# Layer norm, multiplicatively masked attention and top-2 expert mixture with residual

A Trainium2 kernel in raw Bass, and a series of changes to it. Each change is traced through the code, then its result is given.

The kernel walks eight batches of 512 tokens, each as four tiles of 128 rows, with one instruction stream per engine and hand-placed semaphores between the streams. TensorE does the transposes, the attention products, the expert products and the value sums, with a five-bank PSUM ring, two score banks and one transpose bank; most wide products use F32R high and low parts. VectorE does statistics, gates, softmax maxima and final sums, ScalarE does normalisation, exponentials and PSUM copies, and GpSimd forms the inverse deviation, adds the experts and builds the rows of a closing bias matmul. That matmul adds the expert biases and the share of the masked-out tiles, which have score zero and still count in the softmax. Semaphore targets scale with the batch index, and `Chain` makes an engine wait for its own previous step.

## The reference

~~~python
import numpy as np
import jax
import jax.numpy as jnp
def _softmax(x, axis=-1):
    return jax.nn.softmax(x, axis=axis)
def _gelu(x):
    return jax.nn.gelu(x, approximate=True)
def _silu(x):
    return jax.nn.silu(x)
def _sigmoid(x):
    return jax.nn.sigmoid(x)
def _layernorm(x, axis=-1, eps=1e-05):
    m = jnp.mean(x, axis=axis, keepdims=True)
    v = jnp.var(x, axis=axis, keepdims=True)
    return (x - m) / jnp.sqrt(v + eps)
def _scatter_add(tgt, idx, src, axis=0):
    return tgt.at[idx].add(src)
def _segment_sum(src, seg, n):
    return jax.ops.segment_sum(src, seg, n)
kernel_name = 'mk_prb_d1_jaxref_r8_b9cc6a'
def setup_inputs(seed: int=0):
    np.random.seed(seed)
    _w = jnp.asarray
    def _L0_attn_setup():
        import jax, jax.numpy as jnp
        import numpy as np
        DIN = 128
        DOUT = 128
        key = jax.random.key(seed)
        kx, kq, kk, kv = jax.random.split(key, 4)
        B, T = (4, 256)
        x = jax.random.normal(kx, (B, T, DIN), dtype=jnp.float32)
        s = 1.0 / np.sqrt(DIN)
        Wq = jax.random.uniform(kq, (DOUT, DIN), minval=-s, maxval=s, dtype=jnp.float32)
        Wk = jax.random.uniform(kk, (DOUT, DIN), minval=-s, maxval=s, dtype=jnp.float32)
        Wv = jax.random.uniform(kv, (DOUT, DIN), minval=-s, maxval=s, dtype=jnp.float32)
        return {'x': x, 'Wq': Wq, 'Wk': Wk, 'Wv': Wv}
    _L0_attn_in = _L0_attn_setup()
    def _L0_ffn_setup():
        import jax, jax.numpy as jnp
        import numpy as np
        key = jax.random.key(seed)
        k1, k2, k3 = jax.random.split(key, 3)
        B, S, D, E, H = (4, 256, 128, 8, 128)
        x = jax.random.normal(k1, (B, S, D), dtype=jnp.float32)
        Wg = jax.random.normal(k2, (D, E), dtype=jnp.float32) / np.sqrt(D)
        We = jax.random.normal(k3, (E, D, H), dtype=jnp.float32) / np.sqrt(D)
        be = jnp.zeros((E, H), dtype=jnp.float32)
        return {'x': x, 'Wg': Wg, 'We': We, 'be': be}
    _L0_ffn_in = _L0_ffn_setup()
    _d = {'L0_attn_x': _L0_attn_in['x'], 'L0_attn_Wq': _L0_attn_in['Wq'], 'L0_attn_Wk': _L0_attn_in['Wk'], 'L0_attn_Wv': _L0_attn_in['Wv'], 'L0_ffn_Wg': _L0_ffn_in['Wg'], 'L0_ffn_We': _L0_ffn_in['We'], 'L0_ffn_be': _L0_ffn_in['be']}
    _x0 = _d['L0_attn_x']
    _d['L0_attn_x'] = jax.random.normal(jax.random.fold_in(jax.random.key(seed), 1), (8, 512, 128), dtype=_x0.dtype)
    del _x0
    return _d
def reference(L0_attn_x, L0_attn_Wq, L0_attn_Wk, L0_attn_Wv, L0_ffn_Wg, L0_ffn_We, L0_ffn_be):
    def _L0_attn_ref(x, Wq, Wk, Wv):
        import jax, jax.numpy as jnp
        import numpy as np
        DIN = 128
        DOUT = 128
        B, T, _ = x.shape
        q = jnp.einsum('btd,ed->bte', x, Wq)
        k = jnp.einsum('btd,ed->bte', x, Wk)
        v = jnp.einsum('btd,ed->bte', x, Wv)
        attn = jnp.einsum('bqe,bke->bqk', q, k)
        mask = jnp.tril(jnp.ones((T, T), dtype=attn.dtype))
        attn = attn * mask
        attn = jax.nn.softmax(attn / jnp.sqrt(jnp.asarray(T, attn.dtype)), axis=-1)
        return jnp.einsum('bqk,bke->bqe', attn, v)
    def _L0_ffn_ref(x, Wg, We, be):
        import jax, jax.numpy as jnp
        import numpy as np
        B, S, D = x.shape
        E = Wg.shape[1]
        T = B * S
        xf = x.reshape(T, D)
        gates = jax.nn.softmax(xf @ Wg, axis=-1)
        top_g, top_i = jax.lax.top_k(gates, 2)
        top_g = top_g / jnp.sum(top_g, axis=-1, keepdims=True)
        tok = jnp.arange(T)
        dispatch = jnp.zeros((E, T), dtype=gates.dtype)
        for i in range(2):
            dispatch = dispatch.at[top_i[:, i], tok].add(top_g[:, i])
        y = jnp.einsum('td,edh->eth', xf, We) + be[:, None, :]
        out = jnp.einsum('et,eth->th', dispatch, y)
        return out.reshape(B, S, -1)
    x = L0_attn_x
    xn = _layernorm(x, axis=-1)
    x = x + _L0_attn_ref(xn, L0_attn_Wq, L0_attn_Wk, L0_attn_Wv) + _L0_ffn_ref(xn, L0_ffn_Wg, L0_ffn_We, L0_ffn_be)
    return x
_drawn_inputs = setup_inputs
def setup_inputs(seed=0):
    import zlib
    import numpy as np
    out = dict(_drawn_inputs(seed))
    spreads = {'L0_ffn_be': (0.0, 0.1)}
    factors = {'L0_attn_Wq': 8.0, 'L0_attn_Wk': 8.0, 'L0_attn_Wv': 2.834}
    for name, (base, spread) in spreads.items():
        noise = np.random.default_rng([zlib.crc32(name.encode()), seed]).standard_normal(out[name].shape)
        drawn = base * np.exp(spread * noise) if base else spread * noise
        out[name] = jnp.asarray(drawn.astype(out[name].dtype))
    for name, factor in factors.items():
        out[name] = (out[name] * factor).astype(out[name].dtype)
    return out
~~~

## The kernel

This version passes the check below.

~~~python
from contextlib import ExitStack
import concourse.bass as bass
from concourse import mybir
F32 = mybir.dt.float32
F32R = mybir.dt.float32r
U32 = mybir.dt.uint32
ALU = mybir.AluOpType
ACT = mybir.ActivationFunctionType
AX_X = mybir.AxisListType.X
P = 128
EPS = 1e-5
GROUPS = "C0 A0 B0 C1 A1 B1 V0 C2 A2 B2 V1 C3 A3 B3 X SV V2 U V3 BI".split()
RING = 5
C_COLS, AB_COLS = 2 * P + P + 8, 3 * P
OFF = {"C": 0, "A": C_COLS, "B": C_COLS + AB_COLS}
V_AT, G_AT = 2 * P, 3 * P
ROWS = 32
E_ROW = 24
class Chain:
    def __init__(self, engine, sem):
        self.engine, self.sem, self.n, self.base = engine, sem, 0, 0
    def step(self, instruction):
        self.n += 1
        instruction.then_inc(self.sem, 1)
        self.engine.wait_ge(self.sem, self.base + self.n)
def build(nc, x, Wq, Wk, Wv, Wg, We, be, rows, pick, out, looped=False):
    B, T, D = x.shape
    E = Wg.shape[1]
    NT = T // P
    assert D == P and NT == 4 and E == 8
    SCALE = float(T) ** -0.5
    NW = E * P + P + E
    x_v = x.rearrange("b (t p) d -> b p t d", p=P)
    out_v = out.rearrange("b (t p) d -> b p t d", p=P)
    with ExitStack() as ctx:
        def sb(name, shape, dt=F32):
            return ctx.enter_context(nc.sbuf_tensor(name, shape, dt))
        def ps(name):
            return ctx.enter_context(nc.psum_tensor(name, [P, 512], F32))
        def sem(name):
            return ctx.enter_context(nc.semaphore(name))
        wq_s, wk_s, wv_s = (sb(n, [P, P]) for n in ("wq_s", "wk_s", "wv_s"))
        w_f = sb("w_f", [P, NW])
        w_hi, w_lo = (sb(n, [P, NW], F32R) for n in ("w_hi", "w_lo"))
        a_hi, a_lo = (sb(n, [P, P], F32R) for n in ("a_hi", "a_lo"))
        be_s = sb("be_s", [E, P])
        rows_s = sb("rows_s", [P, 1])
        pick_s = sb("pick_s", [E, P])
        be_rows = sb("be_rows", [P, P], F32R)
        ident = sb("ident", [P, P])
        causal = sb("causal", [P, P])
        suffix = sb("suffix", [P, NT, P])
        iota8 = sb("iota8", [P, E])
        half = sb("half", [P, NT])
        x_all = sb("x_all", [P, B * NT * P])
        stats = sb("stats", [P, NT, 6])
        mv = sb("mv", [P, NT, 2])
        veps, rstd, nmr = (sb(n, [P, NT]) for n in ("veps", "rstd", "nmr"))
        xn = sb("xn", [P, NT, P])
        xT_hi, xT_lo, uT_hi, uT_lo = (sb(n, [P, NT * P], F32R) for n in ("xT_hi", "xT_lo", "uT_hi", "uT_lo"))
        v_s = sb("v_s", [P, NT, P + E])
        prob = sb("prob", [P, 2, NT * P])
        probT = sb("probT", [P, 2, NT * P])
        mx, nmx, em, rs, tot, rinv, en = (sb(n, [P, NT]) for n in ("mx", "nmx", "em", "rs", "tot", "rinv", "en"))
        top8 = sb("top8", [P, E])
        idx8 = sb("idx8", [P, E], U32)
        nm1, gsum, grec = (sb(n, [P, 1]) for n in ("nm1", "gsum", "grec"))
        gexp, first, picked, gnum = (sb(n, [P, E]) for n in ("gexp", "first", "picked", "gnum"))
        gate = sb("gate", [P, NT, E])
        ysc = sb("ysc", [P, 2, E, P])
        ffn = sb("ffn", [P, NT, P])
        lhs_rows = sb("lhs_rows", [P, NT * ROWS], F32)
        lhsT_rows = sb("lhsT_rows", [P, P], F32R)
        sv_hi = sb("sv_hi", [P, P], F32R)
        rhs_rows = sb("rhs_rows", [P, NT, P], F32R)
        sv_rows = sb("sv_rows", [P, P], F32R)
        hi_tmp = sb("hi_tmp", [P, NT, E], F32R)
        o_s = sb("o_s", [P, NT, P])
        ring = [ps(f"ring{i}") for i in range(RING)]
        score = [ps("score0"), ps("score1")]
        ptb = ps("ptb")
        names = """w_att w_moe w_const x0 x1 x_rest a_done wvt_done a_ready w_ready be_done be_ready
            wide_done scores_done pt_done pv_done xt_done sv_done dt_done u_done bias_done
            v_ready gexp_ready c_used a_used b_used exp_done em_done pt_ready xn_ready xh_ready xl_ready uh_ready
            ul_ready svh_ready rhs_ready dt_ready veps_ready rstd_ready stats_ready nm1_ready gate_ready nmx_ready
            rinv_ready fin_done out_ready rows_ready ffn_ready sv_rows_ready stored dve_chain act_chain pool_chain
            setup_hi half_ready ident_ready consts_ready"""
        S = {n: sem(n) for n in names.split()}
        block = ctx.enter_context(nc.Block())
        def tile_ap(b, t):
            return x_all[:, bass.ds(b * (NT * P) + t * P, P)]
        def bank(g):
            return ring[GROUPS.index(g) % RING]
        def steady(eng, body, last=B - 1):
            body(0)
            if looped:
                with eng.Fori(1, last) as b:
                    body(b)
            else:
                for b in range(1, last):
                    body(b)
            body(last)
        def steady_chain(eng, body, chain):
            start = chain.n
            chain.base, chain.n = start, 0
            body(0)
            per = chain.n
            if looped:
                with eng.Fori(1, B - 1) as b:
                    chain.base, chain.n = b * per + start, 0
                    body(b)
            else:
                for b in range(1, B - 1):
                    chain.base, chain.n = b * per + start, 0
                    body(b)
            chain.base, chain.n = (B - 1) * per + start, 0
            body(B - 1)
        def is_first(b):
            return isinstance(b, int) and b == 0
        def is_last(b):
            return isinstance(b, int) and b == B - 1
        @block.sync
        def _(sp):
            sp.dma_start(x_all[:, 0:NT * P].rearrange("p (t d) -> p t d", d=P), x_v[0]).then_inc(S["x0"], 16)
            sp.dma_start(wq_s[:], Wq).then_inc(S["w_att"], 16)
            sp.dma_start(wk_s[:], Wk).then_inc(S["w_att"], 16)
            sp.dma_start(w_f[:, OFF["A"]:OFF["A"] + 6 * P].rearrange("p (e h) -> p e h", h=P),
                         We[0:6].rearrange("e d h -> d e h")).then_inc(S["w_moe"], 16)
            sp.dma_start(x_all[:, NT * P:2 * NT * P].rearrange("p (t d) -> p t d", d=P), x_v[1]).then_inc(S["x1"], 16)
            for b in range(2, B):
                sp.dma_start(x_all[:, b * NT * P:(b + 1) * NT * P].rearrange("p (t d) -> p t d", d=P),
                             x_v[b]).then_inc(S["x_rest"], 16)
            def store(b):
                sp.wait_ge(S["out_ready"], b + 1)
                sp.dma_start(out_v[b].rearrange("p t d -> p t d"), o_s[:, :, :]).then_inc(S["stored"], 16)
            for b in range(B):
                store(b)
            sp.wait_ge(S["stored"], 16 * B)
        @block.tensor
        def _(pe):
            def ring_free(g, b):
                n = GROUPS.index(g) - RING
                if n < 0 and is_first(b):
                    if GROUPS[n] == "U":
                        pe.wait_ge(S["uh_ready"], 1)
                        pe.wait_ge(S["ul_ready"], 1)
                    return
                if n < 0:
                    b = b - 1
                prev = GROUPS[n % len(GROUPS)]
                if prev in "XU" and is_last(b):
                    return
                k, t = prev[0], prev[1:]
                if prev == "X":
                    pe.wait_ge(S["xh_ready"], b + 2)
                    pe.wait_ge(S["xl_ready"], b + 2)
                elif prev == "U":
                    pe.wait_ge(S["uh_ready"], b + 2)
                    pe.wait_ge(S["ul_ready"], b + 2)
                elif prev == "SV":
                    pe.wait_ge(S["sv_rows_ready"], b + 1)
                elif prev == "BI":
                    pe.wait_ge(S["out_ready"], b + 1)
                else:
                    pe.wait_ge(S[{"C": "c_used", "A": "a_used", "B": "b_used", "V": "fin_done"}[k]], NT * b + int(t) + 1)
            def three(dst, hi, lo, w_h, w_l):
                nc.tensor.matmul(dst, hi, w_h, start=True, stop=False)
                nc.tensor.matmul(dst, hi, w_l, start=False, stop=False)
                return nc.tensor.matmul(dst, lo, w_h, start=False, stop=True)
            def wide(k, b, t):
                ring_free(f"{k}{t}", b)
                n = C_COLS if k == "C" else AB_COLS
                c = slice(OFF[k], OFF[k] + n)
                r = slice(t * P, (t + 1) * P)
                three(bank(f"{k}{t}")[:, 0:n], xT_hi[:, r], xT_lo[:, r], w_hi[:, c], w_lo[:, c]
                      ).then_inc(S["wide_done"], 1)
            def scores(b, t):
                if t == 0:
                    pe.wait_ge(S["uh_ready"], b + 1)
                    pe.wait_ge(S["ul_ready"], b + 1)
                if not (is_first(b) and t < 2):
                    pe.wait_ge(S["exp_done"], b * NT + t - 1)
                r, n = slice(t * P, (t + 1) * P), (t + 1) * P
                three(score[t % 2][:, 0:n], uT_hi[:, r], uT_lo[:, r], xT_hi[:, 0:n], xT_lo[:, 0:n]
                      ).then_inc(S["scores_done"], 1)
            def transpose_probs(b, t):
                pe.wait_ge(S["exp_done"], b * NT + t + 1)
                if not (is_first(b) and t == 0):
                    pe.wait_ge(S["pt_ready"], b * NT + t)
                if t == NT - 1:
                    pe.wait_ge(S["dt_ready"], b + 1)
                for j in range(t + 1):
                    last = nc.tensor.transpose(ptb[:, j * P:(j + 1) * P], prob[:, t % 2, j * P:(j + 1) * P], ident[:])
                last.then_inc(S["pt_done"], 1)
            def attend(b, t):
                pe.wait_ge(S["pt_ready"], b * NT + t + 1)
                pe.wait_ge(S["v_ready"], b * NT + t + 1)
                ring_free(f"V{t}", b)
                for j in range(t + 1):
                    last = nc.tensor.matmul(bank(f"V{t}")[:, 0:P], probT[:, t % 2, j * P:(j + 1) * P],
                                            v_s[:, j, 0:P], start=(j == 0), stop=(j == t))
                last.then_inc(S["pv_done"], 1)
            def transpose_x(b, ready):
                pe.wait_ge(S["xn_ready"], ready)
                for t in range(NT):
                    last = nc.tensor.transpose(bank("X")[:, t * P:(t + 1) * P], xn[:, t, :], ident[:])
                last.then_inc(S["xt_done"], 1)
            def project_u(ready):
                pe.wait_ge(S["xh_ready"], ready)
                pe.wait_ge(S["xl_ready"], ready)
                dst = bank("U")[:, :]
                nc.tensor.matmul(dst, a_hi[:], xT_hi[:], start=True, stop=False)
                nc.tensor.matmul(dst, a_lo[:], xT_hi[:], start=False, stop=False)
                nc.tensor.matmul(dst, a_hi[:], xT_lo[:], start=False, stop=True).then_inc(S["u_done"], 1)
            def value_sums(b):
                ring_free("SV", b)
                pe.wait_ge(S["v_ready"], b * NT + NT)
                for m in range(1, NT):
                    last = nc.tensor.matmul(bank("SV")[:, 0:P], suffix[:, m, :], v_s[:, m, 0:P],
                                            start=(m == 1), stop=(m == NT - 1))
                last.then_inc(S["sv_done"], 1)
            def transpose_rows(b):
                pe.wait_ge(S["rows_ready"], b + 1)
                pe.wait_ge(S["pt_ready"], b * NT + 3)
                nc.tensor.transpose(ptb[:, 0:P], lhs_rows[:], ident[:]).then_inc(S["dt_done"], 1)
            def bias(b):
                ring_free("BI", b)
                pe.wait_ge(S["rhs_ready"], b + 1)
                pe.wait_ge(S["dt_ready"], b + 1)
                nc.tensor.matmul(bank("BI")[:, :], lhsT_rows[:], rhs_rows[:].rearrange("p t h -> p (t h)"),
                                 start=True, stop=True).then_inc(S["bias_done"], 1)
            pe.wait_ge(S["w_att"], 32)
            nc.tensor.matmul(score[0][:, 0:P], wq_s[:], wk_s[:], start=True, stop=True).then_inc(S["a_done"], 1)
            pe.wait_ge(S["ident_ready"], 1)
            transpose_x(0, NT)
            pe.wait_ge(S["w_const"], 80)
            nc.tensor.transpose(ring[0][:, 0:P], wv_s[:], ident[:]).then_inc(S["wvt_done"], 1)
            nc.tensor.matmul(ptb[:, 0:P], pick_s[:], be_s[:], start=True, stop=True).then_inc(S["be_done"], 1)
            pe.wait_ge(S["a_ready"], 1)
            project_u(1)
            pe.wait_ge(S["w_ready"], 2)
            pe.wait_ge(S["be_ready"], 1)
            pe.wait_ge(S["consts_ready"], 1)
            def body(b):
                wide("C", b, 0)
                wide("A", b, 0)
                scores(b, 0)
                wide("B", b, 0)
                scores(b, 1)
                wide("C", b, 1)
                wide("A", b, 1)
                transpose_probs(b, 0)
                wide("B", b, 1)
                attend(b, 0)
                scores(b, 2)
                wide("C", b, 2)
                wide("A", b, 2)
                transpose_probs(b, 1)
                wide("B", b, 2)
                attend(b, 1)
                scores(b, 3)
                wide("C", b, 3)
                wide("A", b, 3)
                transpose_probs(b, 2)
                wide("B", b, 3)
                ring_free("X", b)
                if not is_last(b):
                    transpose_x(b, b * NT + 2 * NT)
                value_sums(b)
                attend(b, 2)
                transpose_rows(b)
                transpose_probs(b, 3)
                ring_free("U", b)
                if not is_last(b):
                    project_u(b + 2)
                attend(b, 3)
                bias(b)
            steady(pe, body)
        @block.vector
        def _(dve):
            chain = Chain(dve, S["dve_chain"])
            def normal_stats(b, tiles):
                for t in tiles:
                    nc.vector.bn_stats(stats[:, t, :], tile_ap(b, t)).then_inc(S["stats_ready"], 1)
            def normal_finish(b):
                dve.wait_ge(S["stats_ready"], b * NT + NT)
                for t in range(NT):
                    last = nc.vector.bn_aggr(mv[:, t, :], stats[:, t, :])
                chain.step(last)
                nc.vector.tensor_scalar_add(veps[:], mv[:, :, 1], EPS).then_inc(S["veps_ready"], 1)
            def split_lo(dst, src, hi, done):
                nc.vector.tensor_tensor(dst, src, hi.bitcast(F32), ALU.subtract).then_inc(done, 1)
            def gates(b, t):
                lg = v_s[:, t, P:P + E]
                dve.wait_ge(S["v_ready"], b * NT + t + 1)
                chain.step(nc.vector.max(top8[:], lg))
                nc.vector.tensor_scalar(nm1[:], top8[:, 0:1], -1.0, None, ALU.mult).then_inc(S["nm1_ready"], 1)
                chain.step(nc.vector.max_index(idx8[:], top8[:], lg))
                chain.step(nc.vector.tensor_scalar(first[:], iota8[:], idx8[:, 0:1], None, ALU.is_equal))
                chain.step(nc.vector.scalar_tensor_tensor(picked[:], iota8[:], idx8[:, 1:2], first[:],
                                                          ALU.is_equal, ALU.add))
                dve.wait_ge(S["gexp_ready"], b * NT + t + 1)
                chain.step(nc.vector.scalar_tensor_tensor(gnum[:], picked[:], 1.0, gexp[:], ALU.mult, ALU.mult,
                                                          accum_out=gsum[:]))
                chain.step(nc.vector.reciprocal(grec[:], gsum[:]))
                if t == 0 and not is_first(b):
                    dve.wait_ge(S["rows_ready"], b)
                nc.vector.tensor_scalar(gate[:, t, :], gnum[:], grec[:], None, ALU.mult).then_inc(S["gate_ready"], 1)
            def scale_b(b, t):
                dve.wait_ge(S["wide_done"], b * (3 * NT) + 3 * t + 3)
                dve.wait_ge(S["gate_ready"], b * NT + t + 1)
                if not (is_first(b) and t < 2):
                    dve.wait_ge(S["ffn_ready"], b * NT + t - 1)
                nc.vector.tensor_tensor(
                    ysc[:, t % 2, 3:6, :], bank(f"B{t}")[:, 0:AB_COLS].rearrange("p (e h) -> p e h", h=P),
                    gate[:, t, 3:6].unsqueeze(2).to_broadcast([P, 3, P]), ALU.mult).then_inc(S["b_used"], 1)
            def softmax_max(b, t):
                s = score[t % 2]
                dve.wait_ge(S["scores_done"], b * NT + t + 1)
                diag = s[:, t * P:(t + 1) * P]
                chain.step(nc.vector.tensor_tensor(diag, diag, causal[:], ALU.mult))
                chain.step(nc.vector.reduce_max(mx[:, t:t + 1], s[:, 0:(t + 1) * P], AX_X))
                if t == 0 and not is_first(b):
                    dve.wait_ge(S["exp_done"], b * NT)
                if t < NT - 1:
                    ins = nc.vector.tensor_scalar(nmx[:, t:t + 1], mx[:, t:t + 1], -SCALE, 0.0, ALU.mult, ALU.min)
                else:
                    ins = nc.vector.tensor_scalar(nmx[:, t:t + 1], mx[:, t:t + 1], -SCALE, None, ALU.mult)
                ins.then_inc(S["nmx_ready"], 1)
            def softmax_sum(b, t):
                dve.wait_ge(S["exp_done"], b * NT + t + 1)
                total = rs
                if t < NT - 1:
                    dve.wait_ge(S["em_done"], b * (NT - 1) + t + 1)
                    chain.step(nc.vector.scalar_tensor_tensor(tot[:, t:t + 1], em[:, t:t + 1], float(T - (t + 1) * P),
                                                              rs[:, t:t + 1], ALU.mult, ALU.add))
                    total = tot
                if t == 0 and not is_first(b):
                    dve.wait_ge(S["rows_ready"], b)
                nc.vector.reciprocal(rinv[:, t:t + 1], total[:, t:t + 1]).then_inc(S["rinv_ready"], 1)
            def finish_tile(b, t):
                dve.wait_ge(S["pv_done"], b * NT + t + 1)
                dve.wait_ge(S["rinv_ready"], b * NT + t + 1)
                dve.wait_ge(S["ffn_ready"], b * NT + t + 1)
                if t == 0 and not is_first(b):
                    dve.wait_ge(S["stored"], b * 16)
                nc.vector.scalar_tensor_tensor(o_s[:, t, :], bank(f"V{t}")[:, 0:P], rinv[:, t:t + 1], ffn[:, t, :],
                                               ALU.mult, ALU.add).then_inc(S["fin_done"], 1)
            dve.wait_ge(S["x0"], 16)
            normal_stats(0, range(NT))
            normal_finish(0)
            nc.vector.memset(half[:], -0.5).then_inc(S["half_ready"], 1)
            dve.wait_ge(S["xt_done"], 1)
            dve.wait_ge(S["xh_ready"], 1)
            split_lo(xT_lo[:], bank("X")[:], xT_hi[:], S["xl_ready"])
            dve.wait_ge(S["setup_hi"], 1)
            split_lo(a_lo[:], score[0][:, 0:P], a_hi[:], S["a_ready"])
            dve.wait_ge(S["setup_hi"], 2)
            nc.vector.scalar_tensor_tensor(be_rows[:], sv_hi[:].bitcast(F32), rows_s[:], ptb[:, 0:P],
                                           ALU.mult, ALU.add).then_inc(S["be_ready"], 1)
            dve.wait_ge(S["w_ready"], 1)
            split_lo(w_lo[:], w_f[:], w_hi[:], S["w_ready"])
            dve.wait_ge(S["u_done"], 1)
            dve.wait_ge(S["uh_ready"], 1)
            split_lo(uT_lo[:], bank("U")[:], uT_hi[:], S["ul_ready"])
            dve.wait_ge(S["consts_ready"], 1)
            def body(b):
                gates(b, 0)
                softmax_max(b, 0)
                scale_b(b, 0)
                softmax_max(b, 1)
                softmax_sum(b, 0)
                gates(b, 1)
                if not is_last(b):
                    dve.wait_ge(S["x1" if is_first(b) else "x_rest"], 16 if is_first(b) else 16 * (B - 2))
                    normal_stats(b + 1, (0, 1))
                scale_b(b, 1)
                finish_tile(b, 0)
                softmax_max(b, 2)
                softmax_sum(b, 1)
                gates(b, 2)
                if not is_last(b):
                    normal_stats(b + 1, (2, 3))
                    normal_finish(b + 1)
                scale_b(b, 2)
                finish_tile(b, 1)
                softmax_max(b, 3)
                softmax_sum(b, 2)
                gates(b, 3)
                softmax_sum(b, 3)
                scale_b(b, 3)
                if not is_last(b):
                    dve.wait_ge(S["xt_done"], b + 2)
                    dve.wait_ge(S["xh_ready"], b + 2)
                    split_lo(xT_lo[:], bank("X")[:], xT_hi[:], S["xl_ready"])
                dve.wait_ge(S["svh_ready"], b + 1)
                nc.vector.scalar_tensor_tensor(sv_rows[:], sv_hi[:].bitcast(F32), rows_s[:], bank("SV")[:, 0:P],
                                               ALU.mult, ALU.add).then_inc(S["sv_rows_ready"], 1)
                finish_tile(b, 2)
                if not is_last(b):
                    dve.wait_ge(S["u_done"], b + 2)
                    dve.wait_ge(S["uh_ready"], b + 2)
                    split_lo(uT_lo[:], bank("U")[:], uT_hi[:], S["ul_ready"])
                finish_tile(b, 3)
                dve.wait_ge(S["fin_done"], b * NT + NT)
                dve.wait_ge(S["bias_done"], b + 1)
                nc.vector.tensor_tensor(o_s[:].rearrange("p t d -> p (t d)"), o_s[:].rearrange("p t d -> p (t d)"),
                                        bank("BI")[:], ALU.add).then_inc(S["out_ready"], 1)
            steady_chain(dve, body, chain)
        @block.scalar
        def _(act):
            act.dma_start(wv_s[:], Wv).then_inc(S["w_const"], 16)
            act.dma_start(w_f[:, G_AT:G_AT + E], Wg).then_inc(S["w_const"], 16)
            act.dma_start(w_f[:, 0:2 * P].rearrange("p (e h) -> p e h", h=P),
                          We[6:8].rearrange("e d h -> d e h")).then_inc(S["w_moe"], 16)
            act.dma_start(be_s[:], be).then_inc(S["w_const"], 16)
            act.dma_start(rows_s[:], rows).then_inc(S["w_const"], 16)
            act.dma_start(pick_s[:], pick).then_inc(S["w_const"], 16)
            def normalize(b):
                act.wait_ge(S["rstd_ready"], b + 1)
                if not is_first(b):
                    act.wait_ge(S["xt_done"], b)
                for t in range(NT):
                    nc.scalar.activation(xn[:, t, :], tile_ap(b, t), ACT.Identity, bias=nmr[:, t:t + 1],
                                         scale=rstd[:, t:t + 1]).then_inc(S["xn_ready"], 1)
            def value_copy(b, t):
                act.wait_ge(S["wide_done"], b * (3 * NT) + 3 * t + 1)
                if t == 0 and not is_first(b):
                    act.wait_ge(S["pv_done"], b * NT)
                nc.scalar.copy(v_s[:, t, :], bank(f"C{t}")[:, V_AT:V_AT + P + E]).then_inc(S["v_ready"], 1)
            def gate_exp(b, t):
                act.wait_ge(S["v_ready"], b * NT + t + 1)
                act.wait_ge(S["nm1_ready"], b * NT + t + 1)
                if not (is_first(b) and t == 0):
                    act.wait_ge(S["gate_ready"], b * NT + t)
                nc.scalar.activation(gexp[:], v_s[:, t, P:P + E], ACT.Exp,
                                     bias=nm1[:]).then_inc(S["gexp_ready"], 1)
            def scale_experts(b, t):
                act.wait_ge(S["gate_ready"], b * NT + t + 1)
                if not (is_first(b) and t < 2):
                    act.wait_ge(S["ffn_ready"], b * NT + t - 1)
                for i, e in enumerate((6, 7)):
                    last = nc.scalar.mul(ysc[:, t % 2, e, :], bank(f"C{t}")[:, i * P:(i + 1) * P], gate[:, t, e:e + 1])
                last.then_inc(S["c_used"], 1)
                act.wait_ge(S["wide_done"], b * (3 * NT) + 3 * t + 2)
                for e in range(3):
                    last = nc.scalar.mul(ysc[:, t % 2, e, :], bank(f"A{t}")[:, e * P:(e + 1) * P], gate[:, t, e:e + 1])
                last.then_inc(S["a_used"], 1)
            def softmax_exp(b, t):
                act.wait_ge(S["nmx_ready"], b * NT + t + 1)
                if not (is_first(b) and t < 2):
                    act.wait_ge(S["pt_done"], b * NT + t - 1)
                if t == 0 and not is_first(b):
                    act.wait_ge(S["rows_ready"], b)
                n = (t + 1) * P
                nc.scalar.activation(prob[:, t % 2, 0:n], score[t % 2][:, 0:n], ACT.Exp, bias=nmx[:, t:t + 1],
                                     scale=SCALE, accum_out=rs[:, t:t + 1]).then_inc(S["exp_done"], 1)
                if t < NT - 1:
                    nc.scalar.activation(em[:, t:t + 1], nmx[:, t:t + 1], ACT.Exp).then_inc(S["em_done"], 1)
            def probs_copy(b, t):
                act.wait_ge(S["pt_done"], b * NT + t + 1)
                if not (is_first(b) and t < 2):
                    act.wait_ge(S["pv_done"], b * NT + t - 1)
                n = (t + 1) * P
                nc.scalar.copy(probT[:, t % 2, 0:n], ptb[:, 0:n]).then_inc(S["pt_ready"], 1)
            normalize(0)
            act.wait_ge(S["a_done"], 1)
            nc.scalar.copy(a_hi[:], score[0][:, 0:P]).then_inc(S["setup_hi"], 1)
            act.wait_ge(S["xt_done"], 1)
            nc.scalar.copy(xT_hi[:], bank("X")[:]).then_inc(S["xh_ready"], 1)
            act.wait_ge(S["be_done"], 1)
            nc.scalar.copy(sv_hi[:], ptb[:, 0:P]).then_inc(S["setup_hi"], 1)
            act.wait_ge(S["wvt_done"], 1)
            nc.scalar.copy(w_f[:, V_AT:V_AT + P], ring[0][:, 0:P]).then_inc(S["act_chain"], 1)
            act.wait_ge(S["act_chain"], 1)
            act.wait_ge(S["w_moe"], 32)
            act.wait_ge(S["w_const"], 80)
            nc.scalar.copy(w_hi[:], w_f[:]).then_inc(S["w_ready"], 1)
            act.wait_ge(S["u_done"], 1)
            nc.scalar.copy(uT_hi[:], bank("U")[:]).then_inc(S["uh_ready"], 1)
            def body(b):
                value_copy(b, 0)
                gate_exp(b, 0)
                scale_experts(b, 0)
                softmax_exp(b, 0)
                softmax_exp(b, 1)
                value_copy(b, 1)
                gate_exp(b, 1)
                probs_copy(b, 0)
                scale_experts(b, 1)
                softmax_exp(b, 2)
                value_copy(b, 2)
                gate_exp(b, 2)
                probs_copy(b, 1)
                scale_experts(b, 2)
                softmax_exp(b, 3)
                if not is_last(b):
                    normalize(b + 1)
                value_copy(b, 3)
                gate_exp(b, 3)
                probs_copy(b, 2)
                scale_experts(b, 3)
                if not is_last(b):
                    act.wait_ge(S["xt_done"], b + 2)
                    nc.scalar.copy(xT_hi[:], bank("X")[:]).then_inc(S["xh_ready"], 1)
                act.wait_ge(S["sv_done"], b + 1)
                if not is_first(b):
                    act.wait_ge(S["sv_rows_ready"], b)
                nc.scalar.copy(sv_hi[:], bank("SV")[:, 0:P]).then_inc(S["svh_ready"], 1)
                act.wait_ge(S["dt_done"], b + 1)
                if not is_first(b):
                    act.wait_ge(S["bias_done"], b)
                nc.scalar.copy(lhsT_rows[:], ptb[:, 0:P]).then_inc(S["dt_ready"], 1)
                probs_copy(b, 3)
                if not is_last(b):
                    act.wait_ge(S["u_done"], b + 2)
                    nc.scalar.copy(uT_hi[:], bank("U")[:]).then_inc(S["uh_ready"], 1)
            steady(act, body)
        @block.gpsimd
        def _(pool):
            chain = Chain(pool, S["pool_chain"])
            def normal_rstd(b):
                pool.wait_ge(S["veps_ready"], b + 1)
                if not is_first(b):
                    pool.wait_ge(S["xn_ready"], b * NT)
                chain.step(nc.gpsimd.tensor_tensor(rstd[:], veps[:], half[:], ALU.pow))
                chain.step(nc.gpsimd.tensor_tensor(nmr[:], mv[:, :, 0], rstd[:], ALU.mult))
                nc.gpsimd.tensor_scalar(nmr[:], nmr[:], -1.0, None, ALU.mult).then_inc(S["rstd_ready"], 1)
            def sum_experts(b, t):
                y = ysc[:, t % 2, :, :]
                pool.wait_ge(S["a_used"], b * NT + t + 1)
                pool.wait_ge(S["b_used"], b * NT + t + 1)
                chain.step(nc.gpsimd.tensor_tensor(y[:, 0:4, :], y[:, 0:4, :], y[:, 4:8, :], ALU.add))
                chain.step(nc.gpsimd.tensor_tensor(y[:, 0:2, :], y[:, 0:2, :], y[:, 2:4, :], ALU.add))
                chain.step(nc.gpsimd.tensor_tensor(y[:, 0, :], y[:, 0, :], y[:, 1, :], ALU.add))
                if not is_first(b):
                    pool.wait_ge(S["fin_done"], b * NT + t + 1 - NT)
                nc.gpsimd.tensor_tensor(ffn[:, t, :], y[:, 0, :], tile_ap(b, t), ALU.add).then_inc(S["ffn_ready"], 1)
            def bias_rows(b):
                rows3 = lhs_rows[:].rearrange("p (t r) -> p t r", r=ROWS)
                pool.wait_ge(S["gate_ready"], b * NT + NT)
                pool.wait_ge(S["rinv_ready"], b * NT + NT)
                if not is_first(b):
                    pool.wait_ge(S["dt_done"], b)
                chain.step(nc.gpsimd.tensor_copy(hi_tmp[:], gate[:]))
                nc.gpsimd.tensor_copy(rows3[:, :, 0:E], hi_tmp[:].bitcast(F32))
                nc.gpsimd.tensor_copy(rows3[:, :, E:2 * E], hi_tmp[:].bitcast(F32))
                nc.gpsimd.tensor_tensor(rows3[:, :, 2 * E:3 * E], gate[:], hi_tmp[:].bitcast(F32), ALU.subtract)
                n = NT - 1
                chain.step(nc.gpsimd.tensor_tensor(en[:, 0:n], em[:, 0:n], rinv[:, 0:n], ALU.mult))
                chain.step(nc.gpsimd.tensor_copy(hi_tmp[:, 0:n, 0], en[:, 0:n]))
                hi = hi_tmp[:, 0:n, 0].bitcast(F32)
                nc.gpsimd.tensor_copy(rows3[:, 0:n, E_ROW], hi)
                nc.gpsimd.tensor_copy(rows3[:, 0:n, E_ROW + 1], hi)
                nc.gpsimd.tensor_tensor(rows3[:, 0:n, E_ROW + 2], en[:, 0:n], hi,
                                        ALU.subtract).then_inc(S["rows_ready"], 1)
            def bias_rhs(b):
                pool.wait_ge(S["sv_rows_ready"], b + 1)
                if not is_first(b):
                    pool.wait_ge(S["bias_done"], b)
                pool.wait_ge(S["ffn_ready"], b * NT + NT)
                for t in range(NT):
                    r = slice(t * ROWS, (t + 1) * ROWS)
                    ins = nc.gpsimd.tensor_tensor(rhs_rows[r, t, :], sv_rows[r, :].bitcast(F32),
                                                  be_rows[r, :].bitcast(F32), ALU.add)
                    if t < NT - 1:
                        chain.step(ins)
                ins.then_inc(S["rhs_ready"], 1)
                pool.wait_ge(S["rhs_ready"], b + 1)
            chain.step(nc.gpsimd.memset(ident[:], 0.0))
            nc.gpsimd.affine_select(out=ident[:], in_=ident[:], compare_op=ALU.not_equal, fill=1.0, base=0,
                                    pattern=[[-1, P]], channel_multiplier=1).then_inc(S["ident_ready"], 1)
            nc.gpsimd.memset(suffix[:], 0.0)
            pool.wait_ge(S["half_ready"], 1)
            normal_rstd(0)
            chain.step(nc.gpsimd.memset(causal[:], 1.0))
            chain.step(nc.gpsimd.affine_select(out=causal[:], in_=causal[:], compare_op=ALU.is_ge, fill=0.0, base=0,
                                               pattern=[[-1, P]], channel_multiplier=1))
            for m in range(1, NT):
                v = suffix[:, m, :].rearrange("p (t r) -> p t r", r=ROWS)
                chain.step(nc.gpsimd.memset(v[:, 0:m, E_ROW:E_ROW + 3], 1.0))
            chain.step(nc.gpsimd.memset(lhs_rows[:], 0.0))
            chain.step(nc.gpsimd.memset(rhs_rows[:].bitcast(F32), 0.0))
            chain.step(nc.gpsimd.iota(iota8[:], pattern=[[1, E]], base=0, channel_multiplier=0,
                                      allow_small_or_imprecise_dtypes=True))
            pool.sem_inc(S["consts_ready"], 1)
            pool.wait_ge(S["be_ready"], 1)
            def body(b):
                sum_experts(b, 0)
                sum_experts(b, 1)
                if not is_last(b):
                    normal_rstd(b + 1)
                sum_experts(b, 2)
                bias_rows(b)
                sum_experts(b, 3)
                bias_rhs(b)
            steady_chain(pool, body, chain)
_INS = ['L0_attn_x', 'L0_attn_Wq', 'L0_attn_Wk', 'L0_attn_Wv', 'L0_ffn_Wg', 'L0_ffn_We', 'L0_ffn_be']
_OUT = ((8, 512, 128), 'float32')
def kernel(**inputs):
    import numpy as _np
    import concourse.bacc as _bacc
    from concourse import mybir as _mybir
    from concourse.bass_utils import run_bass_kernel_spmd as _run
    nc = _bacc.Bacc("TRN2", target_bir_lowering=False, num_devices=1)
    arrays, args = {}, []
    for name in _INS:
        arrays[f"in_{name}_dram"] = _np.ascontiguousarray(inputs[name])
    r = _np.arange(P) % ROWS
    arrays["in_rows_dram"] = _np.where(((r >= 8) & (r < 16)) | (r == E_ROW + 1), -1.0, 0.0).astype(_np.float32)[:, None]
    arrays["in_pick_dram"] = ((r[None, :] % 8 == _np.arange(8)[:, None]) & (r[None, :] < E_ROW)).astype(_np.float32)
    for k, a in arrays.items():
        args.append(nc.dram_tensor(k, a.shape, _mybir.dt.from_np(a.dtype), kind="ExternalInput").ap())
    shape, dtype = _OUT
    o = nc.dram_tensor("out_0_dram", shape, _mybir.dt.from_np(_np.dtype(dtype)), kind="ExternalOutput").ap()
    build(nc, *args, o)
    return _run(nc, [arrays], core_ids=[0]).results[0]["out_0_dram"]
~~~

## The check

Each version is built for the chip and then run in the instruction-level simulator with its race detector on. The run must end, and the outputs must be finite and agree with the reference within bounds. A version can fail by a data race (a PSUM bank conflict among them), a semaphore race, a deadlock, NaN or inf, wrong values, a read of memory that it has not written, or a refusal by the build. The simulator fills memory that was never written with NaN and refuses most reads of bytes that still belong to an earlier tile.

## Change 1, to the kernel above

~~~diff
--- before.py
+++ after.py
@@ -69,7 +69,7 @@
         gate = sb("gate", [P, NT, E])
         ysc = sb("ysc", [P, 2, E, P])
         ffn = sb("ffn", [P, NT, P])
-        lhs_rows = sb("lhs_rows", [P, NT * ROWS], F32)
+        lhs_rows = sb("lhs_rows", [P, NT * ROWS], F32R)
         lhsT_rows = sb("lhsT_rows", [P, P], F32R)
         sv_hi = sb("sv_hi", [P, P], F32R)
         rhs_rows = sb("rhs_rows", [P, NT, P], F32R)
~~~

The change declares `lhs_rows` as F32R instead of F32 and leaves every instruction that uses it as it was. Two things are to be checked: whether the Pool `memset` of `lhs_rows` and its writes in `bias_rows` are valid with an F32R output, and whether the transpose in `transpose_rows` accepts `lhs_rows` beside the F32 `ident` and `ptb`.

Pool runs `nc.gpsimd.memset(lhs_rows[:], 0.0)`, now straight into an F32R tensor, while the other F32R tensor it clears goes through `rhs_rows[:].bitcast(F32)`. No other line of the kernel writes F32R directly with a memset, and no page allows or forbids it, so this line stays in doubt. The writes in `bias_rows` are `tensor_copy` and `tensor_tensor`; the same kinds already write the F32R tensors `hi_tmp` and `rhs_rows`, so they stand.

`transpose_rows` calls `nc.tensor.transpose(ptb[:, 0:P], lhs_rows[:], ident[:])`. The Trainium skill's page on TensorE describes a transpose as a matmul with the data as one operand and the identity as the other. `lhs_rows` is now F32R and `ident` is `sb("ident", [P, P])`, F32 by default. The two 32-bit types may not be mixed in one matmul: `three`, `project_u` and `bias` pair F32R with F32R, and `transpose_x`, `transpose_probs` and `attend` pair F32 with F32.

The tensor function is printed above the gpsimd function and is traced earlier. `body(0)` reaches `transpose_rows(0)` before any Pool memset exists, so the build stops at the transpose.

Verdict: the build refuses it.

Result: the version was refused by the build.

~~~text
AssertionError: matmul: lhsT has dtype dt.float32r and rhs dt.float32; when either input is float32 or float32r both must have the same dtype (the compiler back end fails NEFF generation with NCC_IBIR034 "Mixing of 32-bit and non-32-bit Matmult inputs not supported"); tensor_copy one operand into a tile of the other's dtype
  line 278, in _: steady(pe, body)
  line 95, in steady: body(0)
  line 271, in body: transpose_rows(b)
  line 225, in transpose_rows: nc.tensor.transpose(ptb[:, 0:P], lhs_rows[:], ident[:]).then_inc(S["dt_done"], 1)
~~~

## Change 2, to the kernel above

This one passes the check and is taken as given; a later change starts from it.

~~~diff
--- before.py
+++ after.py
@@ -82,7 +82,7 @@
         names = """w_att w_moe w_const x0 x1 x_rest a_done wvt_done a_ready w_ready be_done be_ready
             wide_done scores_done pt_done pv_done xt_done sv_done dt_done u_done bias_done
             v_ready gexp_ready c_used a_used b_used exp_done em_done pt_ready xn_ready xh_ready xl_ready uh_ready
-            ul_ready svh_ready rhs_ready dt_ready veps_ready rstd_ready stats_ready nm1_ready gate_ready nmx_ready
+            ul_ready svh_ready rhs_ready dt_ready veps_ready nmean_ready rstd_ready stats_ready nm1_ready gate_ready nmx_ready
             rinv_ready fin_done out_ready rows_ready ffn_ready sv_rows_ready stored dve_chain act_chain pool_chain
             setup_hi half_ready ident_ready consts_ready"""
         S = {n: sem(n) for n in names.split()}
@@ -222,7 +222,7 @@
             def transpose_rows(b):
                 pe.wait_ge(S["rows_ready"], b + 1)
                 pe.wait_ge(S["pt_ready"], b * NT + 3)
-                nc.tensor.transpose(ptb[:, 0:P], lhs_rows[:], ident[:]).then_inc(S["dt_done"], 1)
+                nc.tensor.transpose(ptb[:, 0:P], lhs_rows[:].bitcast(F32), ident[:]).then_inc(S["dt_done"], 1)
             def bias(b):
                 ring_free("BI", b)
                 pe.wait_ge(S["rhs_ready"], b + 1)
~~~

## Change 3, on top of change 2

~~~diff
--- before.py
+++ after.py
@@ -52,10 +52,11 @@
         suffix = sb("suffix", [P, NT, P])
         iota8 = sb("iota8", [P, E])
         half = sb("half", [P, NT])
+        ones = sb("ones", [P, NT, 2, E])
         x_all = sb("x_all", [P, B * NT * P])
         stats = sb("stats", [P, NT, 6])
         mv = sb("mv", [P, NT, 2])
-        veps, rstd, nmr = (sb(n, [P, NT]) for n in ("veps", "rstd", "nmr"))
+        veps, rstd, nmean, nmr = (sb(n, [P, NT]) for n in ("veps", "rstd", "nmean", "nmr"))
         xn = sb("xn", [P, NT, P])
         xT_hi, xT_lo, uT_hi, uT_lo = (sb(n, [P, NT * P], F32R) for n in ("xT_hi", "xT_lo", "uT_hi", "uT_lo"))
         v_s = sb("v_s", [P, NT, P + E])
@@ -69,12 +70,11 @@
         gate = sb("gate", [P, NT, E])
         ysc = sb("ysc", [P, 2, E, P])
         ffn = sb("ffn", [P, NT, P])
-        lhs_rows = sb("lhs_rows", [P, NT * ROWS], F32)
+        lhs_rows = sb("lhs_rows", [P, NT * ROWS], F32R)
         lhsT_rows = sb("lhsT_rows", [P, P], F32R)
         sv_hi = sb("sv_hi", [P, P], F32R)
         rhs_rows = sb("rhs_rows", [P, NT, P], F32R)
         sv_rows = sb("sv_rows", [P, P], F32R)
-        hi_tmp = sb("hi_tmp", [P, NT, E], F32R)
         o_s = sb("o_s", [P, NT, P])
         ring = [ps(f"ring{i}") for i in range(RING)]
         score = [ps("score0"), ps("score1")]
@@ -287,6 +287,9 @@
                 for t in range(NT):
                     last = nc.vector.bn_aggr(mv[:, t, :], stats[:, t, :])
                 chain.step(last)
+                if not is_first(b):
+                    dve.wait_ge(S["rstd_ready"], b)
+                nc.vector.tensor_scalar(nmean[:], mv[:, :, 0], -1.0, None, ALU.mult).then_inc(S["nmean_ready"], 1)
                 nc.vector.tensor_scalar_add(veps[:], mv[:, :, 1], EPS).then_inc(S["veps_ready"], 1)
             def split_lo(dst, src, hi, done):
                 nc.vector.tensor_tensor(dst, src, hi.bitcast(F32), ALU.subtract).then_inc(done, 1)
@@ -542,17 +545,16 @@
                 pool.wait_ge(S["rinv_ready"], b * NT + NT)
                 if not is_first(b):
                     pool.wait_ge(S["dt_done"], b)
-                chain.step(nc.gpsimd.tensor_copy(hi_tmp[:], gate[:]))
-                nc.gpsimd.tensor_copy(rows3[:, :, 0:E], hi_tmp[:].bitcast(F32))
-                nc.gpsimd.tensor_copy(rows3[:, :, E:2 * E], hi_tmp[:].bitcast(F32))
-                nc.gpsimd.tensor_tensor(rows3[:, :, 2 * E:3 * E], gate[:], hi_tmp[:].bitcast(F32), ALU.subtract)
+                g_in = gate[:].unsqueeze(2).to_broadcast([P, NT, 2, E])
+                g_hi = rows3[:, :, 0:2 * E].rearrange("p t (c e) -> p t c e", e=E)
+                chain.step(nc.gpsimd.tensor_tensor(g_hi, g_in, ones[:], ALU.mult))
+                chain.step(nc.gpsimd.tensor_tensor(rows3[:, :, 2 * E:3 * E], gate[:],
+                                                   rows3[:, :, 0:E].bitcast(F32), ALU.subtract))
                 n = NT - 1
+                m_in, r_in = (v[:, 0:n].unsqueeze(2).to_broadcast([P, n, 2]) for v in (em, rinv))
                 chain.step(nc.gpsimd.tensor_tensor(en[:, 0:n], em[:, 0:n], rinv[:, 0:n], ALU.mult))
-                chain.step(nc.gpsimd.tensor_copy(hi_tmp[:, 0:n, 0], en[:, 0:n]))
-                hi = hi_tmp[:, 0:n, 0].bitcast(F32)
-                nc.gpsimd.tensor_copy(rows3[:, 0:n, E_ROW], hi)
-                nc.gpsimd.tensor_copy(rows3[:, 0:n, E_ROW + 1], hi)
-                nc.gpsimd.tensor_tensor(rows3[:, 0:n, E_ROW + 2], en[:, 0:n], hi,
+                chain.step(nc.gpsimd.tensor_tensor(rows3[:, 0:n, E_ROW:E_ROW + 2], m_in, r_in, ALU.mult))
+                nc.gpsimd.tensor_tensor(rows3[:, 0:n, E_ROW + 2], en[:, 0:n], rows3[:, 0:n, E_ROW].bitcast(F32),
                                         ALU.subtract).then_inc(S["rows_ready"], 1)
             def bias_rhs(b):
                 pool.wait_ge(S["sv_rows_ready"], b + 1)
@@ -567,6 +569,7 @@
                         chain.step(ins)
                 ins.then_inc(S["rhs_ready"], 1)
                 pool.wait_ge(S["rhs_ready"], b + 1)
+            chain.step(nc.gpsimd.memset(ones[:], 1.0))
             chain.step(nc.gpsimd.memset(ident[:], 0.0))
             nc.gpsimd.affine_select(out=ident[:], in_=ident[:], compare_op=ALU.not_equal, fill=1.0, base=0,
                                     pattern=[[-1, P]], channel_multiplier=1).then_inc(S["ident_ready"], 1)
@@ -579,7 +582,7 @@
             for m in range(1, NT):
                 v = suffix[:, m, :].rearrange("p (t r) -> p t r", r=ROWS)
                 chain.step(nc.gpsimd.memset(v[:, 0:m, E_ROW:E_ROW + 3], 1.0))
-            chain.step(nc.gpsimd.memset(lhs_rows[:], 0.0))
+            chain.step(nc.gpsimd.memset(lhs_rows[:].bitcast(F32), 0.0))
             chain.step(nc.gpsimd.memset(rhs_rows[:].bitcast(F32), 0.0))
             chain.step(nc.gpsimd.iota(iota8[:], pattern=[[1, E]], base=0, channel_multiplier=0,
                                       allow_small_or_imprecise_dtypes=True))
~~~

The change makes `lhs_rows` F32R, drops `hi_tmp`, forms the high parts in `bias_rows` by broadcast multiplies, and has VectorE write a new `nmean`. Two things are to be checked: whether each subtract in `bias_rows` reads a finished high part rounded from the same value it splits, and whether the `rstd_ready` wait in `normal_finish` is always satisfied by an earlier `normal_rstd`.

In `bias_rows` the first multiply writes `gate` times `ones` into columns 0 to 15 of each 32-column group, rounded to F32R. `ones` was filled by the first Pool `chain.step`. The multiply is itself a `chain.step`, so Pool waits for its completion before the subtract reads columns 0 to 7. Multiplying by 1.0 is exact, so the high part is rounded from `gate` itself. `en` and columns 24 and 25 are the same product `em` times `rinv`, both chained before the last subtract. New `gate`, `em` and `rinv` values wait for `rows_ready`, which that last subtract posts. The memset and the transpose use `lhs_rows` as F32 views.

`normal_finish(b + 1)` waits for `rstd_ready` at b + 1, which `normal_rstd(b)` posts. VectorE has by then passed its wait for `xt_done` at b + 1, in setup or in `body(b - 1)`. That transpose needs `xn_ready` at 4b + 4, hence `normalize(b)`, which waits for `rstd_ready` at b + 1. The count is already there, and `normal_finish(0)` skips the wait, so no circle can form.

Verdict: it passes the check.

Result: the version passed the check.

## Change 4, on top of change 3

~~~diff
--- before.py
+++ after.py
@@ -526,9 +526,9 @@
                 pool.wait_ge(S["veps_ready"], b + 1)
                 if not is_first(b):
                     pool.wait_ge(S["xn_ready"], b * NT)
+                pool.wait_ge(S["nmean_ready"], b + 1)
                 chain.step(nc.gpsimd.tensor_tensor(rstd[:], veps[:], half[:], ALU.pow))
-                chain.step(nc.gpsimd.tensor_tensor(nmr[:], mv[:, :, 0], rstd[:], ALU.mult))
-                nc.gpsimd.tensor_scalar(nmr[:], nmr[:], -1.0, None, ALU.mult).then_inc(S["rstd_ready"], 1)
+                nc.gpsimd.tensor_tensor(nmr[:], nmean[:], rstd[:], ALU.mult).then_inc(S["rstd_ready"], 1)
             def sum_experts(b, t):
                 y = ysc[:, t % 2, :, :]
                 pool.wait_ge(S["a_used"], b * NT + t + 1)
~~~

The change makes `normal_rstd` wait on `nmean_ready` and form `nmr` with one multiply of `nmean` by `rstd`, in place of a multiply and a negation. Two things are to be checked: whether `nmean` holds the current batch's negated means until that multiply has read it, and whether the `pool_chain` counts in `steady_chain` stay consistent with one step fewer per `normal_rstd`.

VectorE writes `nmean` in `normal_finish(b)` as `mv[:, :, 0]` times -1.0 and raises `nmean_ready` to b + 1; `normal_rstd(b)` waits for that count. The next write of `nmean`, in `normal_finish(b + 1)`, stands behind a wait for `rstd_ready` at b + 1. That increment is attached to the multiply which reads `nmean`, so the batch's means stay until they are used. `rstd` is complete because the `pow` is a `chain.step`. The wait for `xn_ready` at 4b holds the new `rstd` and `nmr` back until `normalize(b - 1)` has read the old ones. The negation is exact, so `nmr` is still minus mean times `rstd`.

Setup makes 11 chained steps: `ones`, `ident`, one in `normal_rstd(0)`, two for `causal`, three for `suffix`, `lhs_rows`, `rhs_rows` and `iota8`. `body(0)` makes 12 in `sum_experts`, 1 in `normal_rstd`, 4 in `bias_rows` and 3 in `bias_rhs`, 20 in all. `steady_chain` takes `start` and `per` from these counts, so batch b has base 20b + 11. Batch 7 omits `normal_rstd` and makes 19 from base 151, with no batch after it to miscount.

Verdict: it passes the check.

Result: the version passed the check.
